# A change to a kernel

A Trainium2 kernel in raw Bass. Each change is traced through the code before it is run; then its result is given, and at the end why.

## The inputs

From the reference program:

~~~python
kernel_name = 'mk_decoder_postln_d2_seqx_r4_793a3d'
~~~

The reference program's inputs, by name, type and shape:

~~~text
x: float32 [16, 100, 256]
ctx_1024: float32 [16, 361, 256]
mask_BxS2_bf1: bool [16, 361]
L0_attn_Wq: float32 [256, 1024]
L0_attn_bq: float32 [1024]
L0_attn_Wk: float32 [256, 256]
L0_attn_bk: float32 [256]
L0_attn_Wv: float32 [256, 1024]
L0_attn_bv: float32 [1024]
L0_attn_sink_scalars: float32 [64, 1, 1]
L0_attn_v_nulls: float32 [64, 16]
L0_attn_Wo: float32 [256, 256]
L0_attn_bo: float32 [256]
L0_xattn_Wq: float32 [256, 256]
L0_xattn_bq: float32 [256]
L0_xattn_Wk: float32 [256, 256]
L0_xattn_bk: float32 [256]
L0_xattn_Wv: float32 [256, 256]
L0_xattn_bv: float32 [256]
L0_xattn_Wo: float32 [256, 256]
L0_xattn_bo: float32 [256]
L0_ffn_base_W: float32 [256, 256]
L0_ffn_base_b: float32 [256]
L0_ffn_disc_mu: float32 [8, 256]
L0_ffn_disc_sigma: float32 [8, 256]
L0_ffn_down_W: float32 [8, 256, 64]
L0_ffn_down_b: float32 [8, 64]
L0_ffn_up_W: float32 [8, 64, 256]
L0_ffn_up_b: float32 [8, 256]
L0_ffn_conv_W: float32 [8, 256, 256]
L0_ffn_conv_b: float32 [8, 256]
L1_attn_Wq: float32 [256, 256]
L1_attn_bq: float32 [256]
L1_attn_Wv: float32 [256, 256]
L1_attn_bv: float32 [256]
L1_attn_hyperplanes: float32 [17, 6]
L1_xattn_g_x: float32 [256]
L1_xattn_b_x: float32 [256]
L1_xattn_g_l: float32 [256]
L1_xattn_b_l: float32 [256]
L1_xattn_Wq: float32 [256, 1024]
L1_xattn_Wkv: float32 [256, 2048]
L1_xattn_Wout: float32 [1024, 256]
L1_xattn_g_o: float32 [256]
L1_xattn_b_o: float32 [256]
L1_ffn_Wr: float32 [256, 8]
L1_ffn_br: float32 [8]
L1_ffn_W1: float32 [8, 256, 1024]
L1_ffn_W2: float32 [8, 1024, 256]
~~~

## The kernel

This version passes the check below. Parts that the changes do not touch are left out, as marked.

~~~python
from contextlib import ExitStack
import concourse.bass as bass
import numpy as np
from concourse import mybir
F32 = mybir.dt.float32
U32 = mybir.dt.uint32
U8 = mybir.dt.uint8
BF16 = mybir.dt.bfloat16
ALU = mybir.AluOpType
ACT = mybir.ActivationFunctionType
AX = mybir.AxisListType.X
P = 128
NB, T, D = 16, 100, 256
KD = D // P
NH = 16
DH = D // NH
HG = P // DH
NBR = 4
SC = 361
EPS = 1e-5
BIG = 1e30
class Chain:
    def __init__(self, eng, sem, per):
        self.eng, self.sem, self.per = eng, sem, per
    def start(self, i):
        self.base, self.n = i * self.per, 0
    def after(self, ins):
        ins.then_inc(self.sem, 1)
        self.n += 1
        self.eng.wait_ge(self.sem, self.base + self.n)
    def end(self):
        assert self.n == self.per, (self.sem, self.n)
class Stage:
# ... lines 34 to 43 left out
    def sb(self, name, shape, dt=F32):
        return self.ctx.enter_context(self.nc.sbuf_tensor(f"{self.name}_{name}", shape, dt))
    def ps(self, name, shape):
        return self.ctx.enter_context(self.nc.psum_tensor(f"{self.name}_{name}", shape, F32))
    def sem(self, name):
        self.sems.append(self.nc.alloc_semaphore(f"{self.name}_{name}"))
        return self.sems[-1]
def rows(w):
    return w.rearrange("(k p) n -> p k n", p=P)
def bcast(v, parts):
    n = v.shape[0]
    return v.rearrange("(a n) -> a n", a=1).broadcast_to([parts, n])
# ... lines 56 to 63 left out
        first, last = isinstance(i, int) and i == 0, isinstance(i, int) and i == NB - 1
# ... lines 65 to 83 left out
        last = max(self.all.index(s) for s in self.fronts)
# ... lines 85 to 88 left out
def above(eng, sem, n):
    if not isinstance(n, int) or n > 0:
        eng.wait_ge(sem, n)
# ... lines 92 to 100 left out
def four_in_flight(eng, body):
# ... lines 102 to 104 left out
        body(2 * j + 1, 1)
        body(2 * j + 2, 0)
    for o in range(NB - 3, NB):
# ... lines 108 to 114 stand in the diff
        wq, wv = sb("wq", [P, KD, NBR * D]), sb("wv", [P, KD, NBR * D])
        wk, wo = sb("wk", [P, KD, D]), sb("wo", [P, KD, D])
        bq, bv = sb("bq", [T, NBR * D]), sb("bv", [T, NBR * D])
# ... lines 118 to 128 stand in the diff
        ka = sb("ka", [T, 4, D // 2])
# ... lines 130 to 138 stand in the diff
        num = sb("num", [T, NBR, P])
        cx = sb("cx", [T, D])
        cxT = sb("cxT", [P, KD, T])
        xb, y = sb("xb", [T, D]), sb("y", [T, D])
# ... lines 143 to 149 stand in the diff
        s_w, s_c = sem("weights_loaded"), sem("consts_ready")
        s_xs, s_xTp, s_xT = sem("xs_staged"), sem("xT_in_psum"), sem("xT_ready")
        s_kp, s_kr = sem("k_in_psum"), sem("k_roped")
        s_ks, s_kf = sem("k_square_sums"), sem("k_factors")
        s_kTp, s_kT = sem("kT_in_psum"), sem("kT_ready")
# ... lines 155 to 182 stand in the diff
                def x_turned(f):
                    pe.wait_ge(s_xs, f + 1)
                    above(pe, s_kT, f)
                    for k in range(KD):
# ... lines 187 to 203 stand in the diff
                    pe.wait_ge(s_kr, f + 1)
                    for k in range(KD):
                        last = nc.tensor.transpose(pk[:, k * T:(k + 1) * T], kr[:, k * P:(k + 1) * P],
                                                   ident[0:T, 0:T])
# ... lines 208 to 236 stand in the diff
                        pe.wait_ge(s_G, v * 2 + (g + 1))
                    if c == 0:
                        pe.wait_ge(s_v, v + 1)
                        above(pe, s_yr, v)
                    else:
# ... lines 242 to 253 stand in the diff
                    pe.wait_ge(s_avT, v * 4 + (c + 1))
                    for q in range(4):
                        last = nc.tensor.transpose(pb[0:T, q * P:(q + 1) * P], avT[:, q, :], ident[:, :])
                    last.then_inc(s_oNp, 1)
                def context_turned(o):
                    pe.wait_ge(s_nm, o * 2 + 2)
                    pe.wait_ge(s_oN, o * 4 + 4)
# ... lines 261 to 264 left out
                def out_projected(o):
                    pe.wait_ge(s_cT, o + 1)
                    for k in range(KD):
                        last = nc.tensor.matmul(pb[0:T, 256:512], cxT[:, k, :], wo[:, k, :],
                                                start=k == 0, stop=k == KD - 1)
                    last.then_inc(s_y, 1)
                def body(o, par):
# ... lines 272 to 335 stand in the diff
                    dv.wait_ge(s_kp, f + 1)
                    above(dv, s_kTp, f)
                    ck.after(nc.vector.tensor_tensor(kn[:], pk[0:T, 256:512], bk[:], ALU.add))
                    h = kn[:, :].rearrange("p (h c two) -> p h c two", h=NH, two=2)
                    o = kr[:, :].rearrange("p (h c) -> p h c", h=NH)
                    c = cos[:, :].unsqueeze(1).broadcast_to([T, NH, DH // 2])
                    s = sin[:, :].unsqueeze(1).broadcast_to([T, NH, DH // 2])
                    A = [ka[:, n].rearrange("p (h c) -> p h c", h=NH) for n in range(4)]
                    for n, (x, y_) in enumerate(((0, c), (1, s), (0, s), (1, c))):
                        ins = nc.vector.tensor_tensor(A[n], h[:, :, :, x], y_, ALU.mult)
# ... lines 346 to 351 left out
                def q_biased(f):
                    dv.wait_ge(s_qp, f + 1)
                    above(dv, s_qr, f)
                    nc.vector.tensor_tensor(qn[:, :].rearrange("p (n c) -> p n c", n=2), pq[0:T, :, :],
                                            bq[:, :].rearrange("p (n c) -> p n c", n=2), ALU.add).then_inc(s_qn, 1)
                def k_scaled(f):
                    dv.wait_ge(s_kf, f + 1)
# ... lines 359 to 404 stand in the diff
                        .broadcast_to([T, NBR * HG, DH]), ALU.mult))
                    if g == 0:
                        above(dv, s_cTp, v)
                    nc.vector.reduce_sum(cx[:, g * P:(g + 1) * P], num[:, :, :].rearrange("p r c -> p c r"), AX)\
                        .then_inc(s_nm, 1)
# ... lines 410 to 413 left out
                def residual(o):
                    dv.wait_ge(s_y, o + 1)
                    dv.wait_ge(s_xb, o + 1)
                    nc.vector.scalar_tensor_tensor(out=y[:], in0=pb[0:T, 256:512], scalar=1.0 / NBR, in1=xb[:],
                                                   op0=ALU.mult, op1=ALU.add).then_inc(s_yr, 1)
# ... lines 419 to 424 left out
                    dv.wait_ge(s_rs, o + 1)
                    nc.vector.tensor_scalar(X[0:T, o, :], y[:], mv[:, 0:1], rs[:, 1:2], ALU.subtract, ALU.mult)\
                        .then_inc(s_x, 1)
# ... lines 428 to 483 stand in the diff
            def _(ac):
                def k_factors(f):
# ... lines 486 to 526 stand in the diff
                    nc.scalar.activation(rs[:, 0:1], mv[:, 1:2], ACT.Ln, bias=eps[:, 0:1]).then_inc(s_a3, 1)
                    ac.wait_ge(s_a3, o + 1)
                    nc.scalar.activation(rs[:, 1:2], rs[:, 0:1], ACT.Exp, scale=-0.5).then_inc(s_rs, 1)
                def body(o, par):
                    F, S, V, O = parts(o)
                    f, s, v = o + 3, o + 2, o + 1
                    vp = (par + 1) % 2
                    if V:
# ... lines 535 to 579 stand in the diff
            @block.gpsimd
            def _(po):
# ... lines 582 to 584 left out
                def q_roped(f):
                    po.wait_ge(s_qn, f + 1)
# ... lines 587 to 591 left out
                    A = qa[:, :].rearrange("p (h c) -> p h c", c=DH // 2)
                    B = qb[:, :].rearrange("p (h c) -> p h c", c=DH // 2)
                    b = f * 5
                    nc.gpsimd.tensor_tensor(A, x1, c, ALU.mult).then_inc(s_po, 1)
                    nc.gpsimd.tensor_tensor(B, x2, s, ALU.mult).then_inc(s_po, 1)
                    po.wait_ge(s_po, b + 2)
                    above(po, s_qTp, f)
                    nc.gpsimd.tensor_tensor(o[:, :, 0:DH // 2], A, B, ALU.subtract).then_inc(s_po, 1)
                    po.wait_ge(s_po, b + 3)
                    nc.gpsimd.tensor_tensor(A, x1, s, ALU.mult).then_inc(s_po, 1)
                    nc.gpsimd.tensor_tensor(B, x2, c, ALU.mult).then_inc(s_po, 1)
                    po.wait_ge(s_po, b + 5)
                    nc.gpsimd.tensor_tensor(o[:, :, DH // 2:DH], A, B, ALU.add).then_inc(s_qr, 1)
                def residual(o):
                    above(po, s_yr, o)
                    nc.gpsimd.tensor_tensor(xb[:], X[0:T, o, :], bo[:], ALU.add).then_inc(s_xb, 1)
                def body(o, par):
                    F, S, V, O = parts(o)
# ... lines 610 to 614 left out
                po.wait_ge(s_w, 16 * NW)
                four_in_flight(po, body)
def turned(nc, st, names, d, ident):
# ... lines 618 to 621 left out
    with bank, nc.Block() as block:
        pt = bank.ps("turn", [P, 512])
        @block.sync
        def _(sp):
            for n, t in zip(names, nat):
                sp.dma_start(t[:], rows(d[n])).then_inc(s_l, 16)
# ... lines 628 to 644 left out
def cross_attention(nc, X, ident, d):
    NC, KP_ = 3, 3 * P
    MP = NH // 2
    SCALE = DH ** -0.5
# ... lines 649 to 652 left out
    with st:
        sb, ps, sem = st.sb, st.ps, st.sem
# ... lines 655 to 657 left out
        hmask = sb("hmask", [P, HG])
        qb = sb("qb", [P, KD, T])
        xs, xT = sb("xs", [T, D]), sb("xT", [P, KD, T])
        cn = sb("cn", [P, NC, D])
# ... lines 662 to 664 left out
        va = [sb(f"va{b}", [P, NC, NH, 32]) for b in range(2)]
# ... lines 666 to 674 left out
        pS = ps("pS", [P, 4, 512])
# ... lines 676 to 682 left out
        s_S, s_mx, s_P = sem("scores_in_psum"), sem("max_ready"), sem("exp_ready")
        s_PTp, s_PT, s_AV = sem("probsT_in_psum"), sem("probsT_ready"), sem("values_summed")
        s_av = sem("sums_read")
# ... lines 686 to 689 left out
        NW = 5
        with nc.Block() as block:
# ... lines 692 to 710 left out
            def _(pe):
# ... lines 712 to 756 left out
                def scores(i, b, m):
                    n = i * MP + m
                    if m == 0:
                        pe.wait_ge(s_R, side.front_done(i))
                        pe.wait_ge(s_qm, i + 1)
                    above(pe, s_P, n - 1)
                    for e in range(2):
                        h = 2 * m + e
                        last = nc.tensor.matmul(pS[0:T, 2 * (m % 2) + e, 0:SC], qTm[b][:, h // HG, h % HG, :],
                                                kT[b][:, h // HG, :], start=True, stop=True)
                    last.then_inc(s_S, 1)
# ... lines 768 to 775 left out
                def values(n, i, b, m):
                    pe.wait_ge(s_PT, n + 1)
                    if m == 0:
                        above(pe, s_av, i)
                    for e in range(2):
                        h = 2 * m + e
                        j = h % 4
                        for c in range(NC):
                            last = nc.tensor.matmul(pav[32 * j:32 * j + 32, (h // 4) * T:(h // 4 + 1) * T],
                                                    va[b][:, c, h, :], pT[m % 2][:, e, c * T:(c + 1) * T],
                                                    start=c == 0, stop=c == NC - 1)
                    last.then_inc(s_AV, 1)
# ... lines 788 to 818 left out
            def _(dv):
                ch = Chain(dv, s_dv, 0)
                SET = 9
                def step(name, n, i, b):
# ... lines 823 to 830 left out
                    elif name in ("fv0", "fv1"):
                        dv.wait_ge(s_F, n + 1)
                        for c in ((0, 1) if name == "fv0" else (2,)):
                            ins = nc.vector.tensor_tensor(
# ... lines 835 to 902 left out
            def _(ac):
# ... lines 904 to 921 left out
                def exps(i, m):
# ... lines 923 to 925 left out
                    for e in range(2):
                        ins = nc.scalar.activation(pr[m % 2][:, e, 0:SC], pS[0:T, 2 * (m % 2) + e, 0:SC], ACT.Exp,
                                                   bias=nm[m % 2][:, e:e + 1], scale=SCALE)
# ... lines 929 to 956 left out
            def _(po):
# ... lines 958 to 963 left out
                def q_masked(i, b):
# ... lines 965 to 967 left out
                    for e in range(KD):
                        ins = nc.gpsimd.tensor_tensor(
# ... lines 970 to 990 left out
def expert_adapter(nc, X, ident, d):
    E, R = 8, 64
    st = Stage(nc, "ea")
    with st:
        sb, ps, sem = st.sb, st.ps, st.sem
# ... lines 996 to 1010 left out
        xT = [sb(f"xT{l}", [P, KD, T]) for l in range(2)]
# ... lines 1012 to 1247 left out
def bucket_attention(nc, X, ident, d):
    NQ, HQ, NHP = 4, 4, 6
    NBK = 2 ** NHP
    SCALE = D ** -0.5
    SLOTS = [["fx", "fq"], ["fh"], [], ["fv", "bo"]]
    st = Stage(nc, "ba")
    with st:
        sb, ps, sem = st.sb, st.ps, st.sem
        wqT, wvT = turned(nc, st, ["L1_attn_Wq", "L1_attn_Wv"], d, ident)
        bq, bv = sb("bq", [P, KD]), sb("bv", [T, D])
        hmask = sb("hmask", [P, HG])
        hyp, hb = sb("hyp", [P, HG * NHP]), sb("hb", [T, NHP])
        pw = sb("pw", [T, NH * NHP])
        xs, xT = sb("xs", [T, D]), sb("xT", [P, KD, T])
        qT = [sb(f"qT{b}", [P, KD, T]) for b in range(2)]
        qTm = [sb(f"qTm{b}", [P, KD, HG, T]) for b in range(2)]
        va = [sb(f"va{b}", [T, NH, 32]) for b in range(2)]
# ... lines 1265 to 1268 left out
        A = [sb(f"A{b}", [T, HQ, T]) for b in range(NQ)]
# ... lines 1270 to 1276 left out
        pS = [ps(f"pS{b}", [P, 512]) for b in range(2)]
# ... lines 1278 to 1283 left out
        s_S, s_mx, s_A, s_P = sem("scores_in_psum"), sem("max_ready"), sem("shift_ready"), sem("exp_ready")
        s_PTp, s_PT, s_AV, s_av = (sem(n) for n in ("probsT_in_psum", "probsT_ready", "values_summed", "sums_read"))
        s_mv, s_ln, s_rs, s_x = (sem(n) for n in ("ln_stats", "ln_log", "ln_rstd", "x_done"))
        s_dv, s_dq, s_df, s_pl = sem("setup_chain"), sem("quad_chain"), sem("step_chain"), sem("pool_chain")
        side = Side(SLOTS, s_F, s_R)
        NW = 5 + HG
# ... lines 1290 to 1332 left out
                def scores(i, b, m):
                    n = i * NQ + m
                    if m == 0:
                        pe.wait_ge(s_R, side.front_done(i))
                        pe.wait_ge(s_qm, i + 1)
                        pe.wait_ge(s_dg, i + 1)
                    above(pe, s_mx, 2 * (n - 1))
                    h = HQ * m
                    nc.tensor.matmul(pB[m % 2][:, 0:HQ * T], ones[:, :], dg[b][:, h:h + HQ, :], start=True, stop=True)
                    nc.tensor.matmul(pS[m % 2][0:T, 0:HQ * T], qT[b][:, h // HG, :],
                                     qTm[b][:, h // HG, h % HG:h % HG + HQ, :], start=True, stop=True)\
                        .then_inc(s_S, 1)
# ... lines 1345 to 1351 left out
                def values(n, i, b, m):
                    pe.wait_ge(s_PT, n + 1)
                    if m == 0:
                        above(pe, s_av, i)
                    for j in range(HQ):
                        last = nc.tensor.matmul(pav[32 * j:32 * j + 32, m * T:(m + 1) * T], va[b][:, HQ * m + j, :],
                                                pT[m % 2][:, j * T:(j + 1) * T], start=True, stop=True)
                    last.then_inc(s_AV, 1)
# ... lines 1360 to 1560 left out
def latent_attention(nc, X, ident, d):
    DX = 64
    NE = NH * DX // P
    NC, SK = 4, SC + T
    KP_ = NC * P
    MP = NH // 2
    SCALE = DX ** -0.5
# ... lines 1568 to 1573 left out
        sb, ps, sem = st.sb, st.ps, st.sem
        wq, wkv = sb("wq", [P, KD, NH * DX]), sb("wkv", [P, KD, 2 * NH * DX])
        wo = sb("wo", [P, NE, D])
        gx, bx, gl, bl = (sb(n, [P, KD]) for n in ("gx", "bx", "gl", "bl"))
        go, bo = sb("go", [T, D]), sb("bo", [T, D])
        half = sb("half", [P, 2])
# ... lines 1580 to 1582 left out
        xs, cn = sb("xs", [T, D]), sb("cn", [P, 3, D])
# ... lines 1584 to 1596 left out
        pS = ps("pS", [P, 4, 512])
# ... lines 1598 to 1604 left out
        s_S, s_mx, s_P, s_Z = sem("scores_in_psum"), sem("max_ready"), sem("exp_ready"), sem("probs_ready")
        s_PTp, s_PT, s_AV, s_av = (sem(n) for n in ("probsT_in_psum", "probsT_ready", "values_summed", "sums_read"))
        s_xb, s_mv, s_ln, s_rs, s_x = (sem(n) for n in ("x_plus_bias", "ln_stats", "ln_log", "ln_rstd", "x_done"))
        s_nn = sem("input_applied")
        s_dv, s_dn, s_dy, s_dz = sem("setup_chain"), sem("input_chain"), sem("out_chain"), sem("norm_chain")
        side = Side(SLOTS, s_F, s_R)
        NW = 11
# ... lines 1612 to 1671 left out
                def scores(i, b, m):
                    n = i * MP + m
                    if m == 0:
                        pe.wait_ge(s_R, side.front_done(i))
                        pe.wait_ge(s_mb, i + 1)
                    above(pe, s_P, n - 1)
                    for e in range(2):
                        o = pS[0:T, 2 * (m % 2) + e, 0:SK]
                        nc.tensor.matmul(o, row0[:, 0:T], mb[b][:, 0:SK], start=True, stop=False)
                        last = nc.tensor.matmul(o, qTm[b][:, m, e, :], kT[b][:, m, :], start=False, stop=True)
                    last.then_inc(s_S, 1)
# ... lines 1683 to 1690 left out
                def values(n, b, m):
                    pe.wait_ge(s_PT, n + 1)
                    above(pe, s_av, n)
                    for e in range(2):
                        for c in range(NC):
                            last = nc.tensor.matmul(pav[DX * e:DX * (e + 1), m % 4, :],
                                                    v[b][:, c, (2 * m + e) * DX:(2 * m + e + 1) * DX],
                                                    pT[m % 2][:, e, c * T:(c + 1) * T], start=c == 0, stop=c == NC - 1)
                    last.then_inc(s_AV, 1)
# ... lines 1700 to 1969 left out
def routed_ffn(nc, X, ident, d, out, rows_in, rows_out, s_zero):
    E, F = 8, 1024
    KF = F // P
    st = Stage(nc, "rf")
    with st:
        sb, ps, sem = st.sb, st.ps, st.sem
        w1, w2 = sb("w1", [P, E, KD, F]), sb("w2", [P, E, KF, D])
        gate = sb("gate", [T, NB])
# ... lines 1978 to 1983 left out
        with rt:
# ... lines 1985 to 1988 left out
            xs, xT = rt.sb("xs", [T, D]), rt.sb("xT", [P, KD, T])
# ... lines 1990 to 2106 left out
        with bk:
            xr = [bk.sb(f"xr{l}", [P, D]) for l in range(2)]
            xT = [bk.sb(f"xT{l}", [P, KD, P]) for l in range(2)]
# ... lines 2110 to 2117 left out
            with nc.Block() as block:
# ... lines 2119 to 2142 left out
                def _(pe):
# ... lines 2144 to 2174 left out
                    def two(j):
# ... lines 2176 to 2202 left out
                def _(dv):
# ... lines 2204 to 2218 left out
                    def two(j):
# ... lines 2220 to 2232 left out
        with fn:
            y = fn.sb("y", [T, NB, D])
            st6, mv, rs, eps = fn.sb("st6", [T, NB, 6]), fn.sb("mv", [T, NB, 2]), fn.sb("rs", [T, 2, NB]), fn.sb("eps", [T, 1])
            s_ga, s_z, s_sm, s_mv = fn.sem("rows_gathered"), fn.sem("sums_ready"), fn.sem("stats_ready"), fn.sem("means_ready")
            s_ln, s_rs, s_x, s_out = fn.sem("log_ready"), fn.sem("rstd_ready"), fn.sem("x_done"), fn.sem("out_stored")
            s_gb = [fn.sem(f"gathered{b}") for b in range(4)]
            with nc.Block() as block:
# ... lines 2240 to 2266 left out
                def _(ac):
                    ac.wait_ge(s_z, 1)
                    ac.wait_ge(s_mv, 2 * NB)
                    nc.scalar.activation(rs[:, 0, :], mv[:, :, 1], ACT.Ln, bias=eps[:, 0:1]).then_inc(s_ln, 1)
                    ac.wait_ge(s_ln, 1)
                    nc.scalar.activation(rs[:, 1, :], rs[:, 0, :], ACT.Exp, scale=-0.5).then_inc(s_rs, 1)
# ... lines 2273 to 2279 left out
def build(nc, d, out, stages=6, start=0):
# ... lines 2281 to 2283 left out
    with st:
        X = st.sb("X", [P, NB, D])
        ident, zero = st.sb("ident", [P, P]), st.sb("zero", [P, D])
        s_in, s_out = st.sem("x_loaded"), st.sem("out_stored")
        s_z, s_zero = st.sem("zero_ready"), st.sem("rows_zeroed")
        with nc.Block() as block:
# ... lines 2290 to 2293 left out
            def _(sp):
                sp.dma_start(ident[:], d["c_ident"]).then_inc(s_in, 16)
# ... lines 2296 to 2313 left out
def shape_constants():
    f = np.float32
    inv = (f(1.0) / (f(10000.0) ** (np.arange(0, DH, 2, dtype=f) / f(DH)))).astype(f)
    fr = (np.arange(T, dtype=f)[:, None] * inv[None, :]).astype(f)
    s, t = np.arange(T)[:, None], np.arange(T)[None, :]
    return {
# ... lines 2320 to 2325 stand in the diff
        "c_tri": (s < t).astype(f), "c_experts": np.broadcast_to(np.arange(8, dtype=f), (T, NB, 8)).copy(),
        "c_thresholds": np.broadcast_to(P * np.arange(NTH, dtype=f), (T, 8, NTH)).copy(),
        "c_blocks": np.broadcast_to(np.arange(NBK, dtype=f)[None, :, None], (1, NBK, 8)).copy(),
        "c_ident": np.eye(P, dtype=f),
# ... lines 2330 to 2345 left out
~~~

## The check

Each version is built for the chip and then run in the instruction-level simulator with its race detector on. The run must end, and the outputs must be finite and agree with the reference within bounds. A version can fail by a data race, a semaphore race, a deadlock, NaN or inf, wrong values, a read of memory that it has not written, or a refusal by the build. The simulator fills memory that was never written with NaN and refuses most reads of bytes that still belong to an earlier tile.

## Change 1, to the kernel above

~~~diff
--- before.py
+++ after.py
@@ -108,7 +108,8 @@
         body(o, o % 2)
 def self_attention(nc, X, ident, d):
     CS = float(np.pi / np.sqrt(3.0))
-    NU = HG * NBR * T
+    NT, QR = 4, P // 4
+    NU = NBR * T
     st = Stage(nc, "sa")
     with st:
         sb, ps, sem = st.sb, st.ps, st.sem
@@ -118,11 +119,12 @@
         bk, bo = sb("bk", [T, D]), sb("bo", [T, D])
         cos, sin = sb("cos", [T, DH // 2]), sb("sin", [T, DH // 2])
         causal = sb("causal", [T, T])
-        hmask = sb("hmask", [P, HG])
-        sink, csk = sb("sink", [T, NBR * NH]), sb("csk", [T, NBR * NH])
-        csvn = sb("csvn", [T, NBR * D])
+        cmask, identb = sb("cmask", [T, NBR, T], BF16), sb("identb", [T, T], BF16)
+        odd = sb("odd", [P, 2])
+        sink, csk = sb("sink", [T, NBR * NH]), sb("csk", [T, KD, NBR, HG])
+        vn, csvn = sb("vn", [T, NBR * D]), sb("csvn", [T, KD, NBR, P])
         xs = sb("xs", [T, D])
-        xT = sb("xT", [P, KD, T])
+        xT = [sb(f"xT{b}", [P, KD, T]) for b in range(2)]
         qn, qr = sb("qn", [T, NBR * D]), sb("qr", [T, NBR * D])
         qa, qb = sb("qa", [T, NBR * D // 2]), sb("qb", [T, NBR * D // 2])
         kn, kr = sb("kn", [T, D]), sb("kr", [T, D])
@@ -130,9 +132,8 @@
         ksq, kss, kf = sb("ksq", [T, D]), sb("kss", [T, NH]), sb("kf", [T, NH])
         va = sb("va", [T, 2, NBR * NH, 32])
         qT = sb("qT", [P, KD, NBR, T])
-        kTm = sb("kTm", [P, KD, HG, T])
-        sm = sb("sm", [T, KD, HG, NBR, T])
-        L = sb("L", [T, 2, KD, HG, NBR, T])
+        kTm = [sb(f"kTm{b}", [P, KD, 2, T]) for b in range(2)]
+        L = sb("L", [T, 2, KD, 2, NT, NBR, T])
         avT = sb("avT", [P, 4, T])
         oN = sb("oN", [T, KD, NBR, HG, 32])
         den, alpha = sb("den", [T, NBR, HG]), sb("alpha", [T, NBR, HG])
@@ -143,7 +144,7 @@
         stats, mv, rs = sb("stats", [T, 6]), sb("mv", [T, 2]), sb("rs", [T, 2])
         eps = sb("eps", [T, 1])
         gap = sb("gap", [T, 1])
-        pS = ps("pS", [P, 4, 512])
+        pS = ps("pS", [P, NT, 512])
         pq = ps("pq", [P, 2, 512])
         pk = ps("pk", [P, 512])
         pb = ps("pb", [P, 512])
@@ -155,28 +156,32 @@
         s_qp, s_qn, s_qr = sem("q_in_psum"), sem("q_read"), sem("q_roped")
         s_qTp, s_qT = sem("qT_in_psum"), sem("qT_ready")
         s_vp, s_v = sem("v_in_psum"), sem("v_ready")
-        s_S, s_sm = sem("scores_in_psum"), sem("scores_masked")
-        s_L, s_W, s_G = sem("logs_ready"), sem("softplus_ready"), sem("gated_ready")
+        s_S, s_E, s_L = sem("scores_in_psum"), sem("exps_ready"), sem("logs_ready")
+        s_lo, s_ab = sem("scores_bounded"), sem("scores_abs")
+        s_sp, s_G = sem("softplus_ready"), sem("gated_ready")
         s_av, s_avT = sem("av_in_psum"), sem("av_read")
         s_oNp, s_oN, s_nm = sem("out_in_psum"), sem("out_read"), sem("normed")
         s_cTp, s_cT, s_y, s_yr = sem("ctxT_in_psum"), sem("ctxT_ready"), sem("y_in_psum"), sem("y_read")
         s_mv, s_rs, s_x = sem("ln_stats"), sem("ln_rstd"), sem("x_done")
         s_xb = sem("x_plus_bias")
-        s_d1, s_d2 = sem("setup_chain"), sem("k_rope_chain")
-        s_d4, s_d5, s_d6 = sem("mask_chain"), sem("norm_chain"), sem("ln_chain")
-        s_a1, s_a2, s_a3, s_po = sem("k_factor_chain"), sem("exps_done"), sem("rstd_chain"), sem("q_rope_chain")
-        NW = 14
+        s_d0, s_d1, s_d2 = sem("masks_ready"), sem("setup_chain"), sem("k_rope_chain")
+        s_d5, s_d6 = sem("norm_chain"), sem("ln_chain")
+        s_a1, s_a3, s_po = sem("k_factor_chain"), sem("rstd_chain"), sem("q_rope_chain")
+        NW = 17
         with nc.Block() as block:
             @block.sync
             def _(sp):
+                wo_rows = d["L0_attn_Wo"].rearrange("(g j p c) n -> g p j c n", g=KD, p=2, c=DH)
                 for dst, src in ((wk[:], rows(d["L0_attn_Wk"])), (wq[:], rows(d["L0_attn_Wq"])),
-                                 (wv[:], rows(d["L0_attn_Wv"])), (wo[:], rows(d["L0_attn_Wo"])),
+                                 (wv[:], rows(d["L0_attn_Wv"])),
                                  (bk[:], bcast(d["L0_attn_bk"], T)), (bq[:], bcast(d["L0_attn_bq"], T)),
                                  (bv[:], bcast(d["L0_attn_bv"], T)), (bo[:], bcast(d["L0_attn_bo"], T)),
                                  (cos[:], d["c_cos"]), (sin[:], d["c_sin"]),
-                                 (causal[:], d["c_causal"]), (hmask[:], d["c_hmask"]),
+                                 (causal[:], d["c_causal"]), (odd[:], d["c_odd"]),
                                  (sink[:], bcast(d["L0_attn_sink_scalars"].rearrange("a b c -> (a b c)"), T)),
-                                 (csvn[:], bcast(d["L0_attn_v_nulls"].rearrange("a b -> (a b)"), T))):
+                                 (vn[:], bcast(d["L0_attn_v_nulls"].rearrange("a b -> (a b)"), T)),
+                                 (wo[0:64, 0, :], wo_rows[0, 0]), (wo[64:P, 0, :], wo_rows[0, 1]),
+                                 (wo[0:64, 1, :], wo_rows[1, 0]), (wo[64:P, 1, :], wo_rows[1, 1])):
                     sp.dma_start(dst, src).then_inc(s_w, 16)
             @block.tensor
             def _(pe):
@@ -187,17 +192,17 @@
                         last = nc.tensor.transpose(pk[:, k * T:(k + 1) * T], xs[:, k * P:(k + 1) * P],
                                                    ident[0:T, 0:T])
                     last.then_inc(s_xTp, 1)
-                def k_projected(f):
+                def k_projected(f, par):
                     pe.wait_ge(s_xT, f + 1)
                     for k in range(KD):
-                        last = nc.tensor.matmul(pk[0:T, 256:512], xT[:, k, :], wk[:, k, :],
+                        last = nc.tensor.matmul(pk[0:T, 256:512], xT[par][:, k, :], wk[:, k, :],
                                                 start=k == 0, stop=k == KD - 1)
                     last.then_inc(s_kp, 1)
-                def q_projected(f):
-                    above(pe, s_v, f)
+                def q_projected(f, par):
+                    above(pe, s_qT, f)
                     for n in range(2):
                         for k in range(KD):
-                            last = nc.tensor.matmul(pq[0:T, n, :], xT[:, k, :], wq[:, k, n * 512:(n + 1) * 512],
+                            last = nc.tensor.matmul(pq[0:T, n, :], xT[par][:, k, :], wq[:, k, n * 512:(n + 1) * 512],
                                                     start=k == 0, stop=k == KD - 1)
                     last.then_inc(s_qp, 1)
                 def k_turned(f):
@@ -208,29 +213,37 @@
                     last.then_inc(s_kTp, 1)
                 def q_turned(f):
                     pe.wait_ge(s_qr, f + 1)
-                    pe.wait_ge(s_qn, f + 1)
+                    above(pe, s_v, f)
                     for k in range(KD):
                         for r in range(NBR):
                             last = nc.tensor.transpose(pq[:, k, r * T:(r + 1) * T],
                                                        qr[:, r * D + k * P:r * D + (k + 1) * P], ident[0:T, 0:T])
                     last.then_inc(s_qTp, 1)
-                def v_projected(f):
-                    pe.wait_ge(s_qT, f + 1)
+                def v_projected(s, par, F):
+                    if F:
+                        pe.wait_ge(s_qn, s + 2)
+                    else:
+                        pe.wait_ge(s_qT, s + 1)
+                        above(pe, s_v, s)
                     for n in range(2):
                         for k in range(KD):
-                            last = nc.tensor.matmul(pq[0:T, n, :], xT[:, k, :], wv[:, k, n * 512:(n + 1) * 512],
+                            last = nc.tensor.matmul(pq[0:T, n, :], xT[par][:, k, :], wv[:, k, n * 512:(n + 1) * 512],
                                                     start=k == 0, stop=k == KD - 1)
                     last.then_inc(s_vp, 1)
-                def scores(s, m):
-                    if m == 0:
+                def scores(s, par, u):
+                    g, p = u // 2, u % 2
+                    if u == 0:
                         pe.wait_ge(s_kT, s + 1)
                         pe.wait_ge(s_qT, s + 1)
-                    above(pe, s_sm, s * HG + (m - 1))
-                    g, h = m // 4, 2 * (m % 4)
-                    for e in range(2):
-                        last = nc.tensor.matmul(pS[0:T, 2 * (m % 2) + e, 0:NBR * T], kTm[:, g, h + e, :],
-                                                qT[:, g, :, :], start=True, stop=True)
-                    last.then_inc(s_S, 1)
+                    for half in range(2):
+                        above(pe, s_sp, s * HG + (2 * u - 1 + half))
+                        for j in range(2 * half, 2 * half + 2):
+                            nc.tensor.matmul(pS[0:T, j, 0:NU], identb[:, :], cmask[:, :, :], start=True, stop=False)
+                        for j in range(2 * half, 2 * half + 2):
+                            tile = slice(QR * j, QR * (j + 1))
+                            last = nc.tensor.matmul(pS[0:T, j, 0:NU], kTm[par][tile, g, p, :], qT[tile, g, :, :],
+                                                    start=False, stop=True)
+                        last.then_inc(s_S, 1)
                 def values(v, par, c):
                     g = c // 2
                     if c % 2 == 0:
@@ -242,12 +255,11 @@
                         pe.wait_ge(s_oN, v * 4 + c)
                     for rr in range(2):
                         r = 2 * (c % 2) + rr
-                        for m in range(2):
-                            for j in range(4):
-                                hh = 4 * m + j
+                        for p in range(2):
+                            for j in range(NT):
                                 last = nc.tensor.matmul(
-                                    pb[32 * j:32 * j + 32, (2 * rr + m) * T:(2 * rr + m + 1) * T],
-                                    va[:, par, r * NH + g * HG + hh, :], L[:, par, g, hh, r, :],
+                                    pb[32 * j:32 * j + 32, (2 * rr + p) * T:(2 * rr + p + 1) * T],
+                                    va[:, par, r * NH + g * HG + 2 * j + p, :], L[:, par, g, p, j, r, :],
                                     start=True, stop=True)
                     last.then_inc(s_av, 1)
                 def values_turned(v, c):
@@ -272,64 +284,52 @@
                     F, S, V, O = parts(o)
                     f, s, v = o + 3, o + 2, o + 1
                     vp = (par + 1) % 2
+                    if S:
+                        scores(s, par, 0)
                     if O:
                         context_turned(o)
-                    if S:
-                        scores(s, 0)
                     if F:
                         x_turned(f)
-                    if S:
-                        scores(s, 1)
                     if O:
                         out_projected(o)
-                    if S:
-                        scores(s, 2)
+                    if F:
+                        k_projected(f, vp)
+                        q_projected(f, vp)
                     if V:
                         values(v, vp, 0)
-                    if F:
-                        k_projected(f)
                     if S:
-                        scores(s, 3)
+                        v_projected(s, par, F)
+                        scores(s, par, 1)
                     if V:
                         values_turned(v, 0)
-                    if S:
-                        scores(s, 4)
-                    if V:
-                        values(v, vp, 1)
-                    if F:
-                        q_projected(f)
-                    if V:
-                        values_turned(v, 1)
-                    if S:
-                        scores(s, 5)
-                    if V:
-                        values(v, vp, 2)
-                    if S:
-                        scores(s, 6)
-                    if V:
-                        values_turned(v, 2)
-                    if S:
-                        scores(s, 7)
                     if F:
                         k_turned(f)
                     if V:
+                        values(v, vp, 1)
+                    if S:
+                        scores(s, par, 2)
+                    if V:
+                        values_turned(v, 1)
+                        values(v, vp, 2)
+                    if S:
+                        scores(s, par, 3)
+                    if V:
+                        values_turned(v, 2)
                         values(v, vp, 3)
+                        values_turned(v, 3)
                     if F:
                         q_turned(f)
-                    if V:
-                        values_turned(v, 3)
-                    if F:
-                        v_projected(f)
                 pe.wait_ge(s_w, 16 * NW)
+                pe.wait_ge(s_d0, 2)
                 four_in_flight(pe, body)
             @block.vector
             def _(dv):
-                cs, ck, cm = Chain(dv, s_d1, 0), Chain(dv, s_d2, 5), Chain(dv, s_d4, HG)
+                cs, ck = Chain(dv, s_d1, 0), Chain(dv, s_d2, 5)
                 cn, cf = Chain(dv, s_d5, 2 * 4), Chain(dv, s_d6, 1)
-                def xT_read(f):
+                def xT_read(f, par):
                     dv.wait_ge(s_xTp, f + 1)
-                    above(dv, s_vp, f)
-                    nc.vector.tensor_copy(xT[:, :, :].rearrange("p k t -> p (k t)"), pk[:, 0:KD * T])\
+                    above(dv, s_vp, f - 1)
+                    nc.vector.tensor_copy(xT[par][:, :, :].rearrange("p k t -> p (k t)"), pk[:, 0:KD * T])\
                         .then_inc(s_xT, 1)
                 def k_roped(f):
                     ck.start(f)
@@ -359,46 +359,48 @@
                     o = kr[:, :].rearrange("p (h c) -> p h c", h=NH)
                     nc.vector.tensor_tensor(o, o, kf[:, :].unsqueeze(2).broadcast_to([T, NH, DH]), ALU.mult)\
                         .then_inc(s_kr, 1)
-                def kT_read(f):
+                def kT_read(f, par):
                     dv.wait_ge(s_kTp, f + 1)
                     kk = pk[:, 0:KD * T].rearrange("p (k t) -> p k t", k=KD)
                     nc.vector.tensor_tensor(
-                        kTm[:, :, :, :], kk.unsqueeze(2).broadcast_to([P, KD, HG, T]),
-                        hmask[:, :].unsqueeze(1).unsqueeze(3).broadcast_to([P, KD, HG, T]), ALU.mult).then_inc(s_kT, 1)
-                def v_biased(f, par):
-                    dv.wait_ge(s_vp, f + 1)
+                        kTm[par][:, :, :, :], kk.unsqueeze(2).broadcast_to([P, KD, 2, T]),
+                        odd[:, :].unsqueeze(1).unsqueeze(3).broadcast_to([P, KD, 2, T]), ALU.mult).then_inc(s_kT, 1)
+                def v_biased(s, par):
+                    dv.wait_ge(s_vp, s + 1)
                     nc.vector.tensor_tensor(va[:, par, :, 0:DH],
                                             pq[0:T, :, :].rearrange("p n (h c) -> p (n h) c", c=DH),
                                             bv[:, :].rearrange("p (h c) -> p h c", c=DH), ALU.add).then_inc(s_v, 1)
-                def masked(s, par, m, o):
-                    g, h = m // 4, 2 * (m % 4)
-                    if m == 0:
-                        cm.start(s)
+                def half_of(par, u, half):
+                    return L[:, par, u // 2, u % 2, 2 * half:2 * half + 2].rearrange("t j r q -> t j (r q)")
+                def bounded(s, par, u, o):
+                    if u == 0:
                         above(dv, s_av, o * 4 + 4)
-                    dv.wait_ge(s_S, s * HG + (m + 1))
-                    mask = causal[:, :].unsqueeze(1).unsqueeze(1).broadcast_to([T, 2, NBR, T])
-                    two = pS[0:T, 2 * (m % 2):2 * (m % 2) + 2, 0:NBR * T].rearrange("p e (r t) -> p e r t", r=NBR)
-                    cm.after(nc.vector.tensor_tensor(sm[:, g, h:h + 2, :, :], two, mask, ALU.add))
-                    nc.vector.tensor_scalar(
-                        L[:, par, g, h:h + 2, :, :].rearrange("p h r t -> p (h r t)"),
-                        sm[:, g, h:h + 2, :, :].rearrange("p h r t -> p (h r t)"),
-                        30.0, None, ALU.min).then_inc(s_sm, 1)
-                def softplus(s, par, g):
-                    dv.wait_ge(s_L, s * 2 + (g + 1))
-                    nc.vector.tensor_tensor(L[:, par, g].rearrange("p h r t -> p (h r t)"),
-                                            L[:, par, g].rearrange("p h r t -> p (h r t)"),
-                                            sm[:, g].rearrange("p h r t -> p (h r t)"), ALU.max).then_inc(s_W, 1)
+                    dv.wait_ge(s_S, s * HG + (2 * u + 1))
+                    nc.vector.tensor_scalar(half_of(par, u, 0), pS[0:T, 0:2, 0:NU], 30.0, None, ALU.min)\
+                        .then_inc(s_lo, 1)
+                def softplus(s, par, u, half):
+                    dv.wait_ge(s_L, s * HG + (2 * u + half + 1))
+                    w = half_of(par, u, half)
+                    if half == 0:
+                        ins = nc.vector.tensor_tensor(w, w, pS[0:T, 0:2, 0:NU], ALU.max)
+                    else:
+                        ins = nc.vector.scalar_tensor_tensor(out=w, in0=pS[0:T, 2:4, 0:NU], scalar=0.0, in1=w,
+                                                             op0=ALU.max, op1=ALU.add)
+                    ins.then_inc(s_sp, 1)
+                def out_read(v, c):
+                    g, n = c // 2, v * 4 + c
+                    dv.wait_ge(s_oNp, n + 1)
+                    nc.vector.tensor_copy(oN[:, g, 2 * (c % 2):2 * (c % 2) + 2, :, :].rearrange("p r h c -> p (r h c)"),
+                                          pb[0:T, :]).then_inc(s_oN, 1)
                 def norm(v, g):
                     if g == 0:
                         cn.start(v)
                     dv.wait_ge(s_oN, v * 4 + (g + 1) * 2)
-                    k3 = csk[:, :].rearrange("p (r g h) -> p r g h", r=NBR, g=KD)[:, :, g, :]
-                    v4 = csvn[:, :].rearrange("p (r g c) -> p r g c", r=NBR, g=KD)[:, :, g, :]
-                    cn.after(nc.vector.tensor_tensor(den[:], oN[:, g, :, :, DH], k3, ALU.add))
+                    cn.after(nc.vector.tensor_tensor(den[:], oN[:, g, :, :, DH], csk[:, g], ALU.add))
                     cn.after(nc.vector.reciprocal(alpha[:], den[:]))
                     cn.after(nc.vector.tensor_tensor(num[:, :, :].rearrange("p r (h c) -> p r h c", c=DH),
                                                      oN[:, g, :, :, 0:DH],
-                                                     v4.rearrange("p r (h c) -> p r h c", c=DH), ALU.add))
+                                                     csvn[:, g].rearrange("p r (h c) -> p r h c", c=DH), ALU.add))
                     n3 = num[:, :, :].rearrange("p r (h c) -> p (r h) c", c=DH)
                     cn.after(nc.vector.tensor_tensor(
                         n3, n3, alpha[:, :, :].rearrange("p r h -> p (r h)").unsqueeze(2)
@@ -428,56 +430,74 @@
                 def body(o, par):
                     F, S, V, O = parts(o)
                     f, s, v = o + 3, o + 2, o + 1
+                    if S:
+                        bounded(s, par, 0, o)
                     if O:
                         context_read(o)
-                    if S:
-                        masked(s, par, 0, o)
                     if F:
-                        xT_read(f)
-                    if S:
-                        masked(s, par, 1, o)
+                        xT_read(f, (par + 1) % 2)
                     if O:
                         residual(o)
-                    if S:
-                        masked(s, par, 2, o)
                     if F:
                         k_roped(f)
+                        q_biased(f)
                     if S:
-                        masked(s, par, 3, o)
+                        softplus(s, par, 0, 0)
+                        v_biased(s, par)
+                        bounded(s, par, 1, o)
+                    if V:
+                        out_read(v, 0)
+                    if S:
+                        softplus(s, par, 0, 1)
+                    if F:
+                        k_scaled(f)
+                    if S:
+                        softplus(s, par, 1, 0)
+                        bounded(s, par, 2, o)
                     if O:
                         normed(o)
+                    if F:
+                        kT_read(f, (par + 1) % 2)
                     if S:
-                        masked(s, par, 4, o)
-                    if F:
-                        q_biased(f)
-                        k_scaled(f)
+                        softplus(s, par, 1, 1)
+                    if V:
+                        out_read(v, 1)
                     if S:
-                        masked(s, par, 5, o)
-                        softplus(s, par, 0)
+                        softplus(s, par, 2, 0)
+                        bounded(s, par, 3, o)
                     if V:
                         norm(v, 0)
                     if S:
-                        masked(s, par, 6, o)
-                        masked(s, par, 7, o)
-                    if F:
-                        kT_read(f)
+                        softplus(s, par, 2, 1)
                     if V:
+                        out_read(v, 2)
+                    if S:
+                        softplus(s, par, 3, 0)
+                    if V:
+                        out_read(v, 3)
                         norm(v, 1)
                     if S:
-                        softplus(s, par, 1)
-                    if F:
-                        v_biased(f, (par + 1) % 2)
+                        softplus(s, par, 3, 1)
                 cs.start(0)
                 cs.after(nc.vector.memset(va[:], 0.0))
                 cs.after(nc.vector.memset(va[:, :, :, DH:DH + 1], 1.0))
                 cs.after(nc.vector.memset(eps[:], EPS))
                 dv.wait_ge(s_w, 16 * NW)
+                nc.vector.tensor_copy(cmask[:], causal[:, :].unsqueeze(1).broadcast_to([T, NBR, T])).then_inc(s_d0, 1)
+                nc.vector.tensor_copy(identb[:], ident[0:T, 0:T]).then_inc(s_d0, 1)
+                cs.after(nc.vector.tensor_scalar(odd[:], odd[:], DH ** -0.5, None, ALU.mult))
                 dv.wait_ge(s_c, 1)
                 cs.after(nc.vector.tensor_scalar(sink[:], sink[:], 1e-6, None, ALU.add))
-                cs.after(nc.vector.tensor_scalar(csk[:], sink[:], 1e-6, CS, ALU.add, ALU.mult))
-                v3 = csvn[:, :].rearrange("p (h c) -> p h c", c=DH)
-                cs.after(nc.vector.tensor_tensor(v3, v3, sink[:, :].unsqueeze(2).broadcast_to([T, NBR * NH, DH]),
-                                                 ALU.mult))
+                sk = sink[:, :].rearrange("t (r g j p) -> t g p r j", r=NBR, g=KD, p=2)
+                vl = vn[:, :].rearrange("t (r g j p c) -> t g p r j c", r=NBR, g=KD, p=2, c=DH)
+                vo = csvn[:, :, :, :].rearrange("t g r (p j c) -> t g p r j c", p=2, c=DH)
+                for g in range(KD):
+                    for p in range(2):
+                        cs.after(nc.vector.tensor_scalar(csk[:, g, :, p * NT:(p + 1) * NT], sk[:, g, p],
+                                                         1e-6, CS, ALU.add, ALU.mult))
+                        cs.after(nc.vector.tensor_tensor(vo[:, g, p], vl[:, g, p],
+                                                         sk[:, g, p].unsqueeze(3).broadcast_to([T, NBR, NT, DH]),
+                                                         ALU.mult))
                 cs.after(nc.vector.tensor_scalar(csvn[:], csvn[:], CS, None, ALU.mult))
                 four_in_flight(dv, body)
             @block.scalar
@@ -486,41 +506,39 @@
                     ac.wait_ge(s_ks, f + 1)
                     above(ac, s_kr, f)
                     nc.scalar.activation(kf[:], kss[:], ACT.Ln).then_inc(s_a1, 1)
-                    ac.wait_ge(s_a1, f * 2 + 1)
-                    nc.scalar.activation(kf[:], kf[:], ACT.Exp, scale=-0.5).then_inc(s_a1, 1)
-                    ac.wait_ge(s_a1, f * 2 + 2)
-                    nc.scalar.mul(kf[:], kf[:], DH ** -0.5).then_inc(s_kf, 1)
+                    ac.wait_ge(s_a1, f + 1)
+                    nc.scalar.activation(kf[:], kf[:], ACT.Exp, scale=-0.5).then_inc(s_kf, 1)
                 def qT_read(f):
                     ac.wait_ge(s_qTp, f + 1)
-                    nc.scalar.copy(qT[:, :, :, :].rearrange("p k r t -> p k (r t)"), pq[:, :, 0:NBR * T])\
+                    nc.scalar.copy(qT[:, :, :, :].rearrange("p k r t -> p k (r t)"), pq[:, :, 0:NU])\
                         .then_inc(s_qT, 1)
-                def exponential(s, par, m):
-                    g, h = m // 4, 2 * (m % 4)
-                    ac.wait_ge(s_sm, s * HG + (m + 1))
-                    w = L[:, par, g, h:h + 2].rearrange("p h r t -> p (h r t)")
-                    ins = nc.scalar.activation(w, w, ACT.Exp)
-                    if m % 4 == 3:
-                        ins.then_inc(s_a2, 1)
-                def logarithm(s, par, g):
-                    ac.wait_ge(s_a2, s * 2 + (g + 1))
-                    w = L[:, par, g].rearrange("p h r t -> p (h r t)")
-                    nc.scalar.activation(w, w, ACT.Ln, bias=1.0).then_inc(s_L, 1)
-                def gate(v, par, g):
-                    ac.wait_ge(s_W, v * 2 + (g + 1))
-                    w = L[:, par, g].rearrange("p h r t -> p (h r t)")
-                    nc.scalar.activation(w, w, ACT.Silu, scale=CS).then_inc(s_G, 1)
                 def values_read(v, c):
                     n = v * 4 + c
                     ac.wait_ge(s_av, n + 1)
                     above(ac, s_oNp, n)
                     nc.scalar.copy(avT[:, :, :].rearrange("p q t -> p (q t)"), pb[:, 0:4 * T]).then_inc(s_avT, 1)
-                def out_read(v, c, o):
-                    g, n = c // 2, v * 4 + c
-                    ac.wait_ge(s_oNp, n + 1)
-                    if c % 2 == 0:
-                        above(ac, s_nm, o * 2 + (g + 1))
-                    nc.scalar.copy(oN[:, g, 2 * (c % 2):2 * (c % 2) + 2, :, :].rearrange("p r h c -> p (r h c)"),
-                                   pb[0:T, :]).then_inc(s_oN, 1)
+                def half_of(par, u, half):
+                    return L[:, par, u // 2, u % 2, 2 * half:2 * half + 2].rearrange("t j r q -> t j (r q)")
+                def logs_of_bounded(s, par, u):
+                    n, w = s * HG + 2 * u, half_of(par, u, 0)
+                    ac.wait_ge(s_lo, s * 4 + (u + 1))
+                    nc.scalar.activation(w, w, ACT.Exp).then_inc(s_E, 1)
+                    ac.wait_ge(s_E, n + 1)
+                    nc.scalar.activation(w, w, ACT.Ln, bias=1.0).then_inc(s_L, 1)
+                def logs_of_abs(s, par, u, o):
+                    n, w = s * HG + 2 * u + 1, half_of(par, u, 1)
+                    if u == 0:
+                        above(ac, s_av, o * 4 + 4)
+                    ac.wait_ge(s_S, n + 1)
+                    nc.scalar.activation(w, pS[0:T, 2:4, 0:NU], ACT.Abs).then_inc(s_ab, 1)
+                    ac.wait_ge(s_ab, s * 4 + (u + 1))
+                    nc.scalar.activation(w, w, ACT.Exp, scale=-1.0).then_inc(s_E, 1)
+                    ac.wait_ge(s_E, n + 1)
+                    nc.scalar.activation(w, w, ACT.Ln, bias=1.0).then_inc(s_L, 1)
+                def gate(v, par, g):
+                    ac.wait_ge(s_sp, v * HG + 4 * (g + 1))
+                    w = L[:, par, g].rearrange("t p j r q -> t (p j r q)")
+                    nc.scalar.activation(w, w, ACT.Silu, scale=CS).then_inc(s_G, 1)
                 def rstd(o):
                     ac.wait_ge(s_mv, o + 1)
                     above(ac, s_x, o)
@@ -535,45 +553,34 @@
                         gate(v, vp, 0)
                         gate(v, vp, 1)
                     nc.scalar.preload_act_table_set("natural_log_exp_and_others")
+                    if S:
+                        logs_of_bounded(s, par, 0)
                     if V:
                         values_read(v, 0)
                     if S:
-                        exponential(s, par, 0)
+                        logs_of_abs(s, par, 0, o)
+                    if F:
+                        k_factors(f)
                     if O:
                         rstd(o)
                     if S:
-                        exponential(s, par, 1)
-                    if V:
-                        out_read(v, 0, o)
-                    if S:
-                        exponential(s, par, 2)
+                        logs_of_bounded(s, par, 1)
                     if V:
                         values_read(v, 1)
-                    if F:
-                        k_factors(f)
-                    if V:
-                        out_read(v, 1, o)
                     if S:
-                        exponential(s, par, 3)
-                        logarithm(s, par, 0)
+                        logs_of_abs(s, par, 1, o)
+                        logs_of_bounded(s, par, 2)
                     if V:
                         values_read(v, 2)
                     if S:
-                        exponential(s, par, 4)
-                    if V:
-                        out_read(v, 2, o)
-                    if S:
-                        exponential(s, par, 5)
-                        exponential(s, par, 6)
+                        logs_of_abs(s, par, 2, o)
+                        logs_of_bounded(s, par, 3)
                     if V:
                         values_read(v, 3)
+                    if S:
+                        logs_of_abs(s, par, 3, o)
                     if F:
                         qT_read(f)
-                    if V:
-                        out_read(v, 3, o)
-                    if S:
-                        exponential(s, par, 7)
-                        logarithm(s, par, 1)
                 ac.wait_ge(s_w, 16 * NW)
                 nc.scalar.activation(sink[:], sink[:], ACT.Tanh).then_inc(s_c, 1)
                 four_in_flight(ac, body)
@@ -2320,6 +2327,7 @@
         "c_cos": np.cos(fr).astype(f), "c_sin": np.sin(fr).astype(f),
         "c_causal": np.where(s <= t, 0.0, -BIG).astype(f),
         "c_hmask": (np.arange(P)[:, None] // DH == np.arange(HG)[None, :]).astype(f),
+        "c_odd": (np.arange(P)[:, None] // DH % 2 == np.arange(2)[None, :]).astype(f),
         "c_sel": np.broadcast_to(np.eye(NB, dtype=f), (T, NB, NB)).copy(),
         "c_pow2": np.tile((2.0 ** np.arange(6)).astype(f), (T, NH)),
         "c_half": (np.arange(P)[:, None] // (P // 2) == np.arange(2)[None, :]).astype(f),
~~~

### Trace

1. Hunks in order.
 - Shapes: `NU = NBR * T` (400), `NT, QR = 4, 32`. New `cmask`, `identb` (BF16), `odd`, `vn`. `csk`, `csvn`, `wo` are laid out by (g, p, j). `xT` and `kTm` are doubled, `L` is reshaped, `sm` and `hmask` are dropped.
 - Semaphores: `s_E`, `s_lo`, `s_ab`, `s_sp`, `s_d0` added. `s_sm`, `s_W`, `s_a2`, `s_d4` removed. `NW` 14 to 17.
 - PE: scores become four units `u` of two halves (pS banks 0-1, 2-3), mask added by matmul. `v_projected` moves one stage later. Body reordered.
 - DVE: `bounded`, `softplus` in halves, and `out_read` (from ACT). Body reordered; set-up rewritten.
 - ACT: `logs_of_bounded`, `logs_of_abs`, whole-group `gate`; the kf scale moves into `odd`.
 - Constants: `c_odd` added.

2. Load count. wk, wq, wv, bk, bq, bv, bo, cos, sin, causal, odd, sink, vn are 13, plus four `wo` pieces: 17 = `NW`. The four pieces cover `wo[0:64]` and `wo[64:P]` for both g, so `wo` is fully written. The sources are `[4,16,256]` against a `[64,256]` destination: equal element counts. Nothing printed refuses that.

3. Space. `L` is 2·2·2·4·4·100·4 = 51200 bytes, as before. `sm` (25600) is gone and `kTm` falls from 6400 to 3200. The doubled `xT`, `vn` and `cmask` cost less than is freed.

4. Are the layouts consistent? Head g·8+2j+p sits on partitions 32j+16p of its chunk. `odd` selects p inside row tile j. `values` puts it at block `2*rr+p`, partitions 32j, so `oN` has h = p·4+j. `csk` and `csvn` write the same order through `p * NT` and `(p j c)`, and `wo_rows` uses (p, j, c). Consistent.

5. Score arithmetic. `identb` times `cmask` with start=True writes 0 or about -1e30; the row-tile matmul then adds with start=False into the same bank j. Each row tile has its own bank, which satisfies the Trainium skill's PSUM warning on row tiles. The bounded half gives max(ln(1+exp(min(x,30))), x); the abs half gives max(x,0)+ln(1+exp(-|x|)). A masked x gives 0 in both, so no NaN. PE waits `s_d0` 2 before its first read of the bf16 masks.

6. Buffers under new parities.
 - `xT[vp]` is rewritten after `above(dv, s_vp, f - 1)`, that is after `v_projected(f-2)`.
 - `L[par]` is guarded by `s_av` at o·4+4 on both writers.
 - pq runs q_proj, `s_qn`, v_proj, `s_v`, q_turned, `s_qT`, q_proj: each transition has its wait.
 - qT is rewritten by ACT after `logs_of_abs(s, par, 3, o)` met `s_S` = s·8+8.
 - `oN` is now written and read on DVE, and the norm reads go through `cn.after`.
 
 No unordered access appears here.

7. Score-bank counts. `s_sp` after softplus (u, half) is s·8+2u+half+1. `scores` waits `s * HG + (2 * u - 1 + half)`: for u=1, half 0 needs s·8+1, which is (0,0); half 1 needs s·8+2, which is (0,1). The counts name exactly the previous reader of those two banks. `s_S`, `s_L`, `s_E`, `s_lo`, `s_ab` follow ACT's order b0, a0, b1, a1, and so on, and agree.

8. Can both queues always advance with these waits? PE's printed order around unit 1 is `values(v, vp, 0)`, `v_projected(s, par, F)`, `scores(s, par, 1)`, then `values_turned(v, 0)`. DVE's order is `softplus(s, par, 0, 0)`, `v_biased(s, par)`, `bounded(s, par, 1, o)`, `out_read(v, 0)`, then `softplus(s, par, 0, 1)`.

9. Early bodies. At o=-3 only F runs: projection and turns for f=0, no loop. At o=-2, s=0, f=1, V is off: there is no `out_read`. DVE goes from `bounded(0, par, 1)` straight to `softplus(0, par, 0, 1)`, so `s_sp` reaches 2 and PE's second half of unit 1 proceeds. The later units pass likewise and `s_sp` ends at 8.

10. Body o=-1: s=1, v=0, f=2, par=1.
 - PE: `scores(1, 1, 0)` has waits 7 and 8, both met. x, k and q go through, and `values(0, 0, 0)` runs once `s_G` ≥ 1 and `s_v` ≥ 1. `v_projected` runs after `s_qn` ≥ 3. `scores(1, 1, 1)` half 0 waits `s_sp` ≥ 9.
 - DVE: bounded 0, `xT_read`, `k_roped`, `q_biased`, then softplus (0,0), so `s_sp` = 9. `v_biased` follows. `bounded` for u=1 waits `s_S` ≥ 8+3 = 11, which PE's half 0 supplies.
 - DVE then stands at `dv.wait_ge(s_oNp, n + 1)` with n=0: `s_oNp` ≥ 1.
 - PE stands at `scores(1, 1, 1)` half 1: `s_sp` ≥ 8 + (2-1+1) = 10.

11. Can anything else supply either value? `s_oNp` is incremented by `last.then_inc(s_oNp, 1)` in `values_turned`, whose first call `values_turned(0, 0)` lies behind the blocked scores on PE. The tenth `s_sp` is softplus (0,1), which lies behind the blocked `out_read` on DVE. ACT increments neither: it passes `values_read(0, 0)` and `logs_of_abs(1, 1, 0, -1)`, then waits for `s_lo` or `s_S`. Each queue executes its waits in its own order, so the two block each other for ever.

12. Do later places repeat it? `values_turned(v, 1)` follows scores 2, whose half 1 needs softplus (1,1); DVE has that before `out_read(v, 1)`. Likewise softplus (2,1) stands before `out_read(v, 2)`. Only the first crossing is inverted.

13. Weighing. Layouts, counts and buffer reuse close. The cross-wait in body o=-1 depends on no timing: PE's second half of unit 1 needs softplus (0,1), queued behind `out_read(v, 0)`, which needs a transpose queued behind those same scores. The forecast is a hang in the first body where S and V are both on. An unsupported DMA shape at build is a much smaller possibility.

Verdict before the run: it deadlocks (chance of passing: 3 in 100).

### Result

The version deadlocked.

~~~text
DeadlockException: Deadlock detected!
simulate(): machine quiescent with 54 timeline(s) still parked — deadlock:
  core 0 I-1366: parked on SemWait { wait: SyncWait { sync_type: semaphore, id: 131, ant_name: Some("sa_out_in_psum"), wait_mode: sem_ge_imm, wait_value: Some(1), wait_reg: None }, receive_overhead_ns: 7 }
  core 0 I-2042: parked on SemWait { wait: SyncWait { sync_type: semaphore, id: 129, ant_name: Some("sa_av_in_psum"), wait_mode: sem_ge_imm, wait_value: Some(2), wait_reg: None }, receive_overhead_ns: 4 }
  core 0 I-2519: parked on SemWait { wait: SyncWait { sync_type: semaphore, id: 116, ant_name: Some("sa_q_read"), wait_mode: sem_ge_imm, wait_value: Some(4), wait_reg: None }, receive_overhead_ns: 35 }
[cut]
~~~

## Trying a fix

Steps 10 and 11 found this crossing. The line on `sa_out_in_psum` with value 1 is `out_read(0, 0)`. The line on `sa_av_in_psum` with value 2 fits `values_read(0, 1)`, and `sa_q_read` with value 4 likely is `q_roped(3)`; both only follow. `softplus(s, par, 0, 1)` must precede `out_read(v, 0)`.

~~~diff
--- before.py
+++ after.py
@@ -446,8 +446,7 @@
                         v_biased(s, par)
                         bounded(s, par, 1, o)
+                        softplus(s, par, 0, 1)
                     if V:
                         out_read(v, 0)
-                    if S:
-                        softplus(s, par, 0, 1)
                     if F:
                         k_scaled(f)
~~~

`softplus(s, par, 0, 1)` needs only `values_read(v, 0)` and the unit 0 scores, both ahead of the blocked half, so `s_sp` reaches 10 and `values_turned(v, 0)` follows. No count or buffer changes. The risk is body o=0: `rstd(o)` precedes `logs_of_bounded(s, par, 1)`, which closes a second cycle if the left-out lines give `s_mv` inside `normed(o)` rather than `residual(o)`. The call order makes `residual(o)` likelier. Chance of passing: 76 in 100.

The patched version passed the check.

The run confirms that moving `softplus(s, par, 0, 1)` ahead of `out_read(v, 0)` cures the deadlock; the patched version was not run on a chip. The forecast's "needs only" is false: `v_biased` and `bounded(s, par, 1, o)`, which needs unit 1's first half, stand ahead. Its second cycle guessed at left-out lines and did not appear. Given up is the early copy-out. By the code, `values_turned(v, 0)` before `scores(s, par, 1)` would also serve, untested.

## Why change 1 failed

The deciding rule comes from the code's waits in queue order: two in-order queues block each other when each waits for an increment that lies behind the other's wait. Before the change `out_read` stood on the scalar queue, so the mask work that freed the score banks never queued behind it. The Trainium skill's page on debugging hangs names an unsatisfiable set of semaphore waits as a hang cause, so a chip would hang too (not run).

The trace in hindsight. The trace's forecast was right and its cause is the real one. Steps 10 and 11 decided it. The printed part of the message shows the wait of `out_read(0, 0)`; the tensor engine's wait on `s_sp` for 10 is not among the printed lines and is read from the code. Step 11 is false in one side remark: ACT "then waits for `s_lo` or `s_S`". DVE has already run `bounded(s, par, 1, o)`, so `s_lo` reaches 4 + 2 = 6 and `logs_of_bounded(s, par, 1)` passes; ACT stops in `values_read(0, 1)`. Steps 6 and 9 lean on left-out lines of `parts` and `four_in_flight`. The doubt about the `wo` load's shape is settled as far as the build and the simulator go, since the patched version keeps that load and passes. Step 12's claim that the other crossings are sound agrees with that pass.

To carry over. When a wait moves to another engine's queue, or the order within a queue changes, write the queues' orders side by side for each combination of stages that a body can run, and check that no wait needs an increment queued behind another wait that itself needs work after the first. A call that holds several waits counts as several places in its queue.
